# A change to a kernel

A Trainium2 kernel in raw Bass. Each change is traced through the code before it is run; then its result is given, and at the end why.

## The inputs

From the reference program:

~~~python
kernel_name = 'mk_macaron_d1_jaxref_r2_a7ff87'
~~~

The reference program's inputs, by name, type and shape:

~~~text
L0_attn_x: float32 [1, 4096, 1024]
L0_attn_W_in: float32 [2048, 1024]
L0_attn_conv_w: float32 [1024, 4]
L0_attn_conv_b: float32 [1024]
L0_attn_W_xproj: float32 [96, 1024]
L0_attn_W_dt: float32 [1024, 64]
L0_attn_b_dt: float32 [1024]
L0_attn_A_log: float32 [1024, 16]
L0_attn_Dskip: float32 [1024]
L0_attn_W_out: float32 [1024, 1024]
L0_ffn_weight: float32 [1024, 1024]
L0_ffn_bias: float32 [1024]
~~~

## The kernel

This version passes the check below. Parts that the changes do not touch are left out, as marked.

~~~python
from contextlib import ExitStack
import concourse.bass as bass
from concourse import mybir
ALU = mybir.AluOpType
ACT = mybir.ActivationFunctionType
AX_X = mybir.AxisListType.X
F32 = mybir.dt.float32
F16 = mybir.dt.float16
I32 = mybir.dt.int32
RADD = bass.bass_isa.ReduceOp.add
RABSMAX = bass.bass_isa.ReduceOp.absmax
P = 128
L, D = 4096, 1024
NS = 16
R = 64
G = D // P
HALF = 512
T1 = 512
# ... lines 19 to 24 stand in the diff
WS = 8192.0
YS = 16.0
EXPONENT = 0x7F800000
# ... lines 28 to 31 left out
def wait(eng, sem, count):
    if isinstance(count, int) and count <= 0:
        return
    eng.wait_ge(sem, count)
def wait_alone(eng, sem, count):
    if not isinstance(count, int):
        eng.wait_ge(sem, 1)
    wait(eng, sem, count)
def row_stats(dve, nc, row, stats, mv, vn, idle, chain, ready, read, k):
    for h in range(2):
        ins = nc.vector.bn_stats(stats[:, 6 * h:6 * h + 6], row[:, h * HALF:(h + 1) * HALF])
    ins.then_inc(chain, 1)
# ... lines 44 to 48 left out
    nc.vector.tensor_scalar(vn[:, 0:1], mv[:, 1:2], EPS, 1.0 / (XS * XS), ALU.add, ALU.mult)
    nc.vector.tensor_scalar(vn[:, 1:2], mv[:, 0:1], -1.0, None, ALU.mult).then_inc(ready, 1)
def row_scale(pool, nc, vn, minus_half, sn, ready, chain, done, used, k):
    wait(pool, ready, k + 1)
    wait(pool, used, k)
# ... lines 54 to 60 stand in the diff
        wx = sb("wx", [P, G, R + 2 * NS])
        wdt = sb("wdt", [R, D])
        half_bias = sb("half_bias", [P, D])
        conv_w = sb("conv_w", [P, G, 4])
        conv_b = sb("conv_b", [P, G])
        dt_b = sb("dt_b", [P, G])
        dskip = sb("dskip", [P, D])
        wu = [wu_all[:, 0], wu_all[:, 1]]
        xin = [sb(f"xin{i}", [P, D]) for i in range(2)]
# ... lines 70 to 76 stand in the diff
        u = [sb(f"u{i}", [P, G, T1]) for i in range(2)]
        late = sb("late", [P, 4 * 2 * T1])
        y0 = [late[:, i * 2 * T1:(i + 1) * 2 * T1].rearrange("p (t n) -> p t n", t=TT1) for i in range(2)]
        rel = [late[:, (4 + i) * T1:(5 + i) * T1] for i in range(2)]
        ex = [late[:, (6 + i) * T1:(7 + i) * T1] for i in range(2)]
        w_parts = [late[:, i * 4 * T1:(i + 1) * 4 * T1].bitcast(F16).rearrange("p (a k m) -> p a k m", a=2, k=2)
                   for i in range(2)]
        late2 = sb("late2", [P, 4 * T1])
        lg = [late2[:, i * T1:(i + 1) * T1] for i in range(2)]
        dtu = [late2[:, (2 + i) * T1:(3 + i) * T1] for i in range(2)]
        w_stage = [u[1][:, 0:4, :].rearrange("p g t -> p (g t)"), u[1][:, 4:8, :].rearrange("p g t -> p (g t)"), late2[:]]
        ffn_stage = wu_all.rearrange("p a k m -> p (a k m)").bitcast(F32)
        xdbl = sb("xdbl", [R + 2 * NS, T1])
        ct = sb("ct", [P, TT1, NS])
# ... lines 91 to 101 left out
        def bank(name, shape=(P, HALF)):
            return ctx.enter_context(nc.psum_tensor(name, list(shape), F32))
        p_tr = [bank(f"p_tr{i}") for i in range(2)]
        p_ffn = [bank(f"p_ffn{i}") for i in range(2)]
        p_u = [bank(f"p_u{i}") for i in range(2)]
        p_s = [bank(f"p_s{i}") for i in range(2)]
# ... lines 108 to 115 left out
        xb_done, x1_done = sem("xb_done"), sem("x1_done")
        x1_stored = [sem(f"x1_stored{i}") for i in range(2)]
        ln_chain = [sem(f"ln{i}_chain") for i in range(2)]
        stats_ready = [sem(f"stats{i}_ready") for i in range(2)]
        pow_done = [sem(f"pow{i}_done") for i in range(2)]
        scale_ready = [sem(f"scale{i}_ready") for i in range(2)]
        xn_done = [sem(f"xn{i}_done") for i in range(2)]
        tr_full = [[sem(f"tr{n}_full{i}") for i in range(2)] for n in range(2)]
# ... lines 124 to 126 left out
        xz_stored = [sem(f"xz_stored{i}") for i in range(2)]
        u_full, up_done, conv_chain, conv_done = sem("u_full"), sem("up_done"), sem("conv_chain"), sem("conv_done")
        silu_done = sem("silu_done")
        s_full = [sem(f"s_full{i}") for i in range(2)]
        s_free = [sem(f"s_free{i}") for i in range(2)]
        y0_stored = [sem(f"y0_stored{i}") for i in range(2)]
        b_stored, ct_stored = sem("b_stored"), sem("ct_stored")
        hb_stored = sem("half_bias_stored")
        abs_done, exp_done, ln_done = sem("abs_done"), sem("exp_done"), sem("ln_done")
# ... lines 136 to 141 stand in the diff
        NU = len(units) // 2
        def last(k):
            return isinstance(k, int) and k + 1 >= L // P
        def s_units(j, phase, kinds="xycd"):
            before = sum(per_phase[j][:phase]) + sum(sum(n) for n in per_phase[:j])
            return [(v, *units[v]) for v in range(before, before + per_phase[j][phase]) if units[v][0] in kinds]
# ... lines 148 to 151 left out
        def unit_at(d, kind, g):
            v = units.index((kind, g))
            return v % 2, d * NU + v // 2 + 1
# ... lines 155 to 158 left out
        def had_u(i, j):
            before = i if j else i - 1
            return not isinstance(i, int) or 0 <= before < C1
        ITEMS, PER_STEP = 24, 3
        def w_items(i, j):
            if not isinstance(i, int) or i > 0:
# ... lines 165 to 181 stand in the diff
            for j in range(TT1):
                step(-1, 1, j, True, False, False)
            for j in range(TT1):
                step(0, 0, j, True, True, False)
            for i in range(1, C1 - 1):
                for j in range(TT1):
                    step(i, i % 2, j, True, True, True)
            tail()
        with nc.Block() as block:
            @block.sync
            def _(sp):
# ... lines 193 to 220 left out
                with nc.allow_non_contiguous_dma(reason="small constants"):
# ... lines 222 to 225 left out
                    load_w(t)
                def s_stores(d, j, phase):
# ... lines 228 to 253 stand in the diff
                    for a in range(2):
                        sp.dma_start(dram["xz"][bass.ds(i * 2, 2), a].rearrange("h p n -> p h n"),
                                     xz[par][:, a].rearrange("p h k t -> p h (k t)")).then_inc(xz_stored[par], 16)
                def tail():
# ... lines 258 to 265 stand in the diff
                        s_stores(i - 1, j, 0)
                        s_stores(i - 1, j, 1)
                    for t, m, q, split in w_items(i, j):
                        if split and m:
# ... lines 270 to 273 left out
                    if k == 2:
                        sp.wait_ge(const_done, 1)
                        sp.dma_start(dram["hb"], half_bias[:]).then_inc(hb_stored, 16)
                    if f_on:
                        wait_alone(sp, x1_done, k * 2 + 2)
                        sp.dma_start(dram["x1"][bass.ds(k * P, P), :], x1[j % 2][:]).then_inc(x1_stored[j % 2], 16)
# ... lines 280 to 343 left out
            def _(act):
# ... lines 345 to 349 left out
                def high(n, k, dst, b):
                    wait(act, tr_full[n][b], k + 1)
                    nc.scalar.activation(dst, p_tr[b][:].rearrange("p (g t) -> p g t", g=4), ACT.Copy).then_inc(hi_done[n][b], 1)
                def u_work(i, g):
                    q = i * G + g
                    wait(act, u_full, q + 1)
                    wait(act, conv_done, q - 1)
                    nc.scalar.activation(up[g % 2][:, 3:3 + T1], p_u[g % 2][:], ACT.Copy,
                                         scale=consts["u_scale"]).then_inc(up_done, 1)
                def silu(i, par, g):
                    q = i * G + g
                    wait(act, conv_done, q + 1)
                    if g == 0:
                        wait(act, dtu_done, (i - 1) * G)
                        b, m = unit_at(i - 2, "y", G - 1)
                        wait(act, s_full[b], m)
                    nc.scalar.activation(u[par][:, g, :], acc[g % 2][:], ACT.Silu).then_inc(silu_done, 1)
                def s_work(d, j, phase):
                    for unit in s_units(j, phase, "xd"):
# ... lines 369 to 379 stand in the diff
                            softplus_ln(d, g)
# ... lines 381 to 401 stand in the diff
                    wait(act, exp_done, d * G + g + 1)
                    nc.scalar.activation(log, mag, ACT.Ln, bias=1.0).then_inc(ln_done, 1)
                def tail():
                    for b in range(2):
# ... lines 406 to 425 stand in the diff
                    nc.scalar.mul(half_bias[:], half_bias[:], 0.5).then_inc(const_done, 1)
                    for h in range(4):
                        act.wait_ge(tern_step, 1 + h)
                        nc.scalar.activation(tern[:, 2 * h:2 * h + 2, :].rearrange("p k m -> p (k m)"),
                                             ffn_stage[:, h * 2 * D:(h + 1) * 2 * D], ACT.Copy, bias=-ROUND
# ... lines 431 to 443 left out
                def step(i, par, j, f_on, u_on, s_on):
                    k = (i + 1) * TT1 + j
                    before = (i if j else i - 1, (2 * j - 1) % G)
                    if turned(k, f_on):
                        f, jj, into = (i + 1, j - 1, xz[1 - par]) if j else (i, TT1 - 1, xz[par])
# ... lines 449 to 485 left out
            def _(dve):
# ... lines 487 to 490 left out
                def conv(i, g):
                    q = i * G + g
                    src, dst = up[g % 2], acc[g % 2]
                    nc.vector.tensor_copy(src[:, 0:3], halo[:, g, :]).then_inc(conv_chain, 1)
                    wait(dve, conv_chain, q * 4 + 1)
                    wait(dve, up_done, q + 1)
                    wait(dve, silu_done, q - 1)
                    nc.vector.tensor_scalar(dst[:], src[:, 0:T1], conv_w[:, g, 0:1], conv_b[:, g:g + 1],
                                            ALU.mult, ALU.add).then_inc(conv_chain, 1)
                    for tap in (1, 2):
                        wait(dve, conv_chain, q * 4 + 1 + tap)
                        nc.vector.scalar_tensor_tensor(out=dst[:], in0=src[:, tap:tap + T1], scalar=conv_w[:, g, tap:tap + 1],
                                                       in1=dst[:], op0=ALU.mult, op1=ALU.add).then_inc(conv_chain, 1)
                    nc.vector.tensor_copy(halo[:, g, :], src[:, T1:T1 + 3])
                    wait(dve, conv_chain, q * 4 + 4)
                    nc.vector.scalar_tensor_tensor(out=dst[:], in0=src[:, 3:3 + T1], scalar=conv_w[:, g, 3:4],
                                                   in1=dst[:], op0=ALU.mult, op1=ALU.add).then_inc(conv_done, 1)
                def s_work(d, dpar, j, phase):
                    for unit in s_units(j, phase, "cy") + s_units_before(j, phase):
# ... lines 510 to 530 stand in the diff
                        wait(dve, exp_done, q + 1)
                        nc.vector.tensor_scalar(res[:], mag, 1.0, -1.0, ALU.add, ALU.add).then_inc(sp_chain, 1)
                        wait(dve, sp_chain, q * 3 + 1)
                        nc.vector.tensor_tensor(res[:], mag, res[:], ALU.subtract).then_inc(sp_chain, 1)
                        wait(dve, ln_done, q + 1)
                        wait(dve, sp_chain, q * 3 + 2)
                        nc.vector.tensor_tensor(res[:], log, res[:], ALU.add).then_inc(sp_chain, 1)
                        wait(dve, sp_chain, q * 3 + 3)
                        wait(dve, dtu_done, q - 1)
                        wait(dve, dt_stored[g % 2], (d * (G // 2) + g // 2) * 32)
                        nc.vector.tensor_tensor(dt[g % 2][:], res[:], pos, ALU.add).then_inc(dt_done, 1)
                def tail():
                    for b in range(2):
                        hi, lo = (xz[LPAR][:, a, 1, 4 * b:4 * b + 4, P:2 * P] for a in range(2))
# ... lines 545 to 561 stand in the diff
                    ins_.then_inc(w_small, 1)
                    dve.wait_ge(w_small, steps[0])
# ... lines 564 to 665 left out
            def _(pe):
                def turn(n, k):
                    wait(pe, xn_done[n], k + 1)
                    for b in range(2):
# ... lines 670 to 674 left out
                        for q in range(4):
                            g = 4 * b + q
                            mm = nc.tensor.transpose(p_tr[b][:, q * P:(q + 1) * P], xn[n][:, g * P:(g + 1) * P], ident[:])
                        mm.then_inc(tr_full[n][b], 1)
                def ffn(k):
                    wait(pe, x1_done, k * 2)
                    for h in range(2):
                        for g in range(G):
# ... lines 683 to 686 left out
                            for a in range(2):
                                mm = nc.tensor.matmul(p_ffn[h][:], xt[:, a, g, :], tern[:, g, h * HALF:(h + 1) * HALF],
                                                      start=(g == 0 and a == 0), stop=(g == G - 1 and a == 1))
                        mm.then_inc(ffn_full, 1)
                def u_product(i, par, g):
                    wait(pe, up_done, i * G + g - 1)
                    n = 0
                    for kk in range(G):
                        for wa, xa in ((0, 0), (0, 1), (1, 0)):
                            mm = nc.tensor.matmul(p_u[g % 2][:].rearrange("p (h t) -> p h t", h=2),
                                                  wu[wa][:, kk, g * P:(g + 1) * P], xz[par][:, xa, :, kk, :],
                                                  start=(n == 0), stop=(n == 3 * G - 1))
                            n += 1
                    mm.then_inc(u_full, 1)
                def s_work(d, dpar, j, phase):
# ... lines 702 to 709 stand in the diff
                            for q in range(G):
                                wait(pe, silu_done, d * G + q + 1)
                                mm = nc.tensor.matmul(ps[0:R + 2 * NS, :], wx[:, q, :], u[dpar][:, q, :],
                                                      start=(q == 0), stop=(q == G - 1))
                        if kind == "y":
                            wait(pe, silu_done, d * G + g + 1)
# ... lines 716 to 744 stand in the diff
                        turn(1, k - 1)
                    if f_on:
# ... lines 747 to 749 left out
                    if u_on:
                        if j == 0:
                            for b in range(2):
                                wait(pe, tr_split[1][b], i * TT1 + TT1)
# ... lines 754 to 761 left out
                        u_product(i, par, 2 * j + 1)
                    if s_on:
# ... lines 764 to 770 stand in the diff
        wz = sb("wz", [P, 2, G, D], F16)
        wo = sb("wo", [P, 2, G, D], F16)
        carry = sb("carry", [P, NS, G])
# ... lines 774 to 785 stand in the diff
        xz = sb("xz_2", [P, 2, G, T2], F16)
        x1 = [sb(f"x1_2{t}", [P, D]) for t in range(TT2)]
        q = [sb(f"q{i}", [P, HALF]) for i in range(2 * TT2)]
        tokt = sb("tokt", [P, 2, G, P], F16)
        minus_ident = sb("minus_ident", [P, P], F16)
        xn = sb("xn_2", [P, D])
        y2 = sb("y2", [P, D])
# ... lines 793 to 796 left out
        def banks(name, n, shape=(P, HALF)):
            return [ctx.enter_context(nc.psum_tensor(f"{name}{i}", list(shape), F32)) for i in range(n)]
        p_da = banks("p_da", 2)
        p_ht = banks("p_ht", TT2, (P, D))
        p_g = banks("p_g", 2)
# ... lines 802 to 813 stand in the diff
        last_kept = sem("last_h_kept")
        ht_full = [sem(f"ht_full{t}") for t in range(TT2)]
# ... lines 816 to 822 left out
        ln_chain, stats_ready, pow_done, scale_ready, xn_done = (
# ... lines 824 to 872 left out
        with nc.Block() as block:
            @block.sync
            def _(sp):
                def load_scan(c, par):
                    for t in range(TT2):
                        wait(sp, y_added[t], (c - 1) * NS)
                    with nc.allow_non_contiguous_dma(reason="64 bytes a token"):
                        sp.dma_start(ct[par][:], dram["ct"][bass.ds(c * T2, T2), :].rearrange("(t p) n -> p t n", p=P)
                                     ).then_inc(ct_loaded[par], 16)
                def load_dtu(c, f):
# ... lines 883 to 895 stand in the diff
                        b, m = place(c - 1, "t", 1, 1)
                        wait_alone(sp, g_full[b], m + 1)
                    for t in range(TT2):
                        sp.dma_start(y[par][t][:], dram["y0"][bass.ds(c * T2 + t * P, P), :]).then_inc(y_loaded[par], 16)
# ... lines 900 to 906 stand in the diff
                    if not (isinstance(c, int) and c == 0):
                        b, m = place(c - 1, "z", 0, 1)
                        wait_alone(sp, g_full[b], m + 1)
                    for a in range(2):
                        sp.dma_start(xz[:, a].rearrange("p k t -> p (k t)"),
                                     dram["xz"][bass.ds(c, 1), a].rearrange("c p n -> p (c n)")).then_inc(xz_loaded, 16)
                def load_x1(c, t):
# ... lines 914 to 916 left out
                    sp.dma_start(x1[t][:], dram["x1"][bass.ds(c * T2 + t * P, P), :]).then_inc(x1_loaded[t], 16)
                def load_edge(c):
# ... lines 919 to 921 left out
                    with nc.allow_non_contiguous_dma(reason="a column"):
                        sp.dma_start(edge_dt[:, 0, :], dram["dt"][bass.ds(c, 1)].rearrange(
                            "c p g t -> p (c g) t")[:, :, 0]).then_inc(edge_loaded, 16)
# ... lines 925 to 935 stand in the diff
                    load_xz(0)
                def store(c, t, x):
                    b, m = place(c + 1 + t, "f", t, x)
                    wait(sp, g_free[b], m + 1)
                    sp.dma_start(out[bass.ds(c * T2 + t * P, P), x * HALF:(x + 1) * HALF],
                                 x1[t][:, x * HALF:(x + 1) * HALF]).then_inc(o_stored[t][x], 16)
# ... lines 942 to 978 left out
            def _(pool):
                def edge_argument(c, par):
                    wait(pool, edge_loaded, c * 16)
                    nc.gpsimd.tensor_tensor(factor[par][:], edge_dt[:].to_broadcast([P, NS, G]),
                                            neg_a[:].rearrange("p g n -> p n g"), ALU.mult).then_inc(edge_arg, 1)
# ... lines 984 to 986 left out
                def times_b(i, par, n):
                    if n % NB == 0:
                        wait(pool, b_loaded[n // NB % 2], (i * (NS // NB // 2) + n // NB // 2 + 1) * 16)
                    state = dbu[n % 2]
                    for f in range(2):
                        k = 2 * i + f
# ... lines 993 to 999 stand in the diff
                    wait(pool, carry_done, (i - 1) * 2 + n // (NS // 2) + 1)
                    nc.gpsimd.tensor_tensor(state[:, :, 0], state[:, :, 0], carry[:, n, :], ALU.add).then_inc(dbu_done, 1)
                def carry_over(c, cpar, half):
# ... lines 1003 to 1005 left out
                    nc.gpsimd.tensor_tensor(carry[:, of, :], last_h[:, of, :], factor[1 - cpar][:, of, :],
                                            ALU.mult).then_inc(carry_done, 1)
                def add_part(c, cpar, n):
                    into, sums, done = (y[cpar][1], Y_SUM, y_summed[cpar]) if n in Y_SUM else (y2, Y2_SUM, y2_summed)
                    wait(pool, y_added[1], c * NS + n + 1)
                    if sums.index(n):
                        wait(pool, *summed(c, sums[sums.index(n) - 1]))
                    pool.dma_start(into[:], part[part_of(c, n) % 3][:], accum_op=ALU.add).then_inc(done, 16)
                def merge(c, cpar):
                    wait(pool, *summed(c, Y2_SUM[-1]))
                    wait(pool, *summed(c, Y_SUM[Y_SUM.index(MERGE) - 1]))
# ... lines 1017 to 1352 left out
def macaron_block(nc, ins, out):
    dram = {
        "x1": nc.dram_tensor("x1_scratch", [L, D], F32, kind="Internal").ap(),
        "xz": nc.dram_tensor("xz_scratch", [C2, 2, P, G * T2], F16, kind="Internal").ap(),
        "y0": nc.dram_tensor("y0_scratch", [L, D], F32, kind="Internal").ap(),
        "dt": nc.dram_tensor("dt_scratch", [C2, P, G, T2], F32, kind="Internal").ap(),
        "dtu": nc.dram_tensor("dtu_scratch", [C2, P, G, T2], F32, kind="Internal").ap(),
        "b": nc.dram_tensor("b_scratch", [C2, NS, T2], F32, kind="Internal").ap(),
        "hb": nc.dram_tensor("half_bias_scratch", [P, D], F32, kind="Internal").ap(),
        "ct": nc.dram_tensor("ct_scratch", [L, NS], F32, kind="Internal").ap(),
    }
    split = [nc.dram_tensor(f"{n}_split", [P, 2 * G * D], F16, kind="Internal").ap() for n in ("wz", "wo")]
    with ExitStack() as ctx:
        def sem(name):
            return ctx.enter_context(nc.semaphore(name))
        tern = ctx.enter_context(nc.sbuf_tensor("tern", [P, G, D], F16))
        ident = ctx.enter_context(nc.sbuf_tensor("ident", [P, P], F32))
# ... lines 1370 to 1378 stand in the diff
    import concourse.bacc as bacc
    from concourse.bass_utils import run_bass_kernel_spmd
    arrays = {"x": L0_attn_x.reshape(L, D), "W_ffn": L0_ffn_weight.T, "bias": L0_ffn_bias, "W_in": L0_attn_W_in.T,
# ... lines 1382 to 1386 left out
    ins = {n: nc.dram_tensor("in_" + n, list(a.shape), mybir.dt.from_np(a.dtype), kind="ExternalInput").ap()
# ... lines 1388 to 1392 left out
~~~

## The check

Each version is built for the chip and then run in the instruction-level simulator with its race detector on. The run must end, and the outputs must be finite and agree with the reference within bounds. A version can fail by a data race, a semaphore race, a deadlock, NaN or inf, wrong values, a read of memory that it has not written, or a refusal by the build. The simulator fills memory that was never written with NaN and refuses most reads of bytes that still belong to an earlier tile.

## Change 1, to the kernel above

~~~diff
--- before.py
+++ after.py
@@ -19,6 +19,8 @@
 C1 = L // T1
 TT1 = T1 // P
 T2 = 256
+NB = 2
+NR = 6
 C2 = L // T2
 TT2 = T2 // P
 XS = 512.0
@@ -54,7 +56,7 @@
     nc.gpsimd.tensor_tensor(sn[:, 0:1], vn[:, 0:1], minus_half, ALU.pow).then_inc(chain, 1)
     wait(pool, chain, k + 1)
     nc.gpsimd.tensor_tensor(sn[:, 1:2], vn[:, 1:2], sn[:, 0:1], ALU.mult).then_inc(done, 1)
-def first_pass(nc, sem, ins, tern, wu_all, consts, neg_a, ident, split_dram, dram):
+def first_pass(nc, sem, ins, tern, wu_all, consts, neg_a, ident, split_dram, dram, ahead):
     with ExitStack() as ctx:
         def sb(name, shape, dt=F32):
             return ctx.enter_context(nc.sbuf_tensor(name, shape, dt))
@@ -70,7 +72,8 @@
         x1 = [sb(f"x1_{i}", [P, D]) for i in range(2)]
         xn = [sb(f"xn{i}", [P, D]) for i in range(2)]
         xt = sb("xt", [P, 2, G, P], F16)
-        xz = [sb(f"xz{i}", [P, 2, 2, G, T2], F16) for i in range(2)]
+        xz_shared = ahead["tile"][:].bitcast(F16).rearrange("p (a h k t) -> p a h k t", a=2, h=2, k=G)
+        xz = [xz_shared, sb("xz1", [P, 2, 2, G, T2], F16)]
         up = [sb(f"up{i}", [P, T1 + 3]) for i in range(2)]
         acc = [sb(f"acc{i}", [P, T1]) for i in range(2)]
         halo = sb("halo", [P, G, 3])
@@ -136,6 +139,7 @@
         sp_chain, dt_done, dtu_done = sem("softplus_chain"), sem("dt_done"), sem("dtu_done")
         dt_stored = [sem(f"dt_stored{i}") for i in range(2)]
         a_done = sem("a_done")
+        last_full, last_free = ([sem(f"last_d{n}{i}") for i in range(4)] for n in ("_full", "_free"))
         units = [("y", 0), ("x", 0), ("y", 1), ("c", 0), ("d", 0), ("y", 2), ("d", 1), ("y", 3), ("d", 2), ("d", 3),
                  ("y", 4), ("d", 4), ("y", 5), ("d", 5), ("y", 6), ("d", 6), ("d", 7), ("y", 7)]
         per_phase = [(1, 1, 1, 1), (1, 1, 1, 2), (1, 1, 1, 1), (1, 2, 1, 1)]
@@ -165,17 +169,23 @@
                 return []
             first = ((i + 1) * TT1 + j) * PER_STEP
             return [(t, t // 8, t % 4, t % 8 >= 4) for t in range(first, first + PER_STEP)]
-        BEATS = [(0, 1), (2, 3, 4), (5, 6), (7, 8), (9, 10), (11, 12), (13, 14), (15, 16, 17)]
         LAST, LPAR = C1 - 1, (C1 - 1) % 2
-        last_rel = rel + [xin[0][:, 0:T1], xin[0][:, T1:2 * T1]]
-        last_ex = ex + [xin[1][:, 0:T1], xin[1][:, T1:2 * T1]]
-        last_lg = lg + [xn[0][:, 0:T1], xn[0][:, T1:2 * T1]]
-        def beat_units(b, kinds):
-            return [(v, *units[v]) for v in BEATS[b] if units[v][0] in kinds]
+        spare = [t[:, h * T1:(h + 1) * T1] for t in (*xin, *xn, *x1) for h in range(2)]
+        last_rel, last_ex, last_lg = (old + spare[4 * k:4 * k + 4] for k, old in enumerate((rel, ex, lg)))
+        GROUPS = [(0, 1, 2), (3, 4, 5), (6, 7)]
+        p_d = [*p_ffn, *p_tr]
+        on_p_s = [("y", 0), ("y", 1), ("x", 0), ("c", 0)] + [("y", g) for g in range(2, G)]
         def softplus_ring(d, g):
             if d == LAST:
-                return last_rel[g % 4], last_ex[g % 4], last_lg[g % 4]
+                return last_rel[g % 6], last_ex[g % 6], last_lg[g % 6]
             return rel[g % 2], ex[g % 2], lg[g % 2]
+        def bank_of(d, v, kind, g):
+            if d < LAST:
+                return p_s[v % 2], s_full[v % 2], s_free[v % 2], d * NU + v // 2 + 1
+            if kind == "d":
+                return p_d[g % 4], last_full[g % 4], last_free[g % 4], g // 4 + 1
+            v = on_p_s.index((kind, g))
+            return p_s[v % 2], s_full[v % 2], s_free[v % 2], d * NU + v // 2 + 1
         def drive(eng, step, prologue, tail):
             if prologue:
                 prologue()
@@ -228,26 +238,27 @@
                     for unit in s_units(j, phase, "xcy") + s_units_before(j, phase):
                         s_store(d, *unit)
                 def s_store(d, v, kind, g):
-                        if kind == "x":
-                            wait_alone(sp, s_free[v % 2], d * NU + v // 2 + 1)
-                            sp.dma_start(dram["b"][bass.ds(d * 2, 2)].rearrange("h n t -> n h t"),
-                                         xdbl[R:R + NS, :].rearrange("n (h t) -> n h t", h=2)).then_inc(b_stored, 16)
-                        if kind == "c":
-                            wait_alone(sp, s_free[v % 2], d * NU + v // 2 + 1)
-                            with nc.allow_non_contiguous_dma(reason="64 bytes a token"):
-                                sp.dma_start(dram["ct"][bass.ds(d * T1, T1), :].rearrange("(t p) n -> p t n", p=P),
-                                             ct[:]).then_inc(ct_stored, 16)
-                        if kind == "y" and g % 2:
-                            wait_alone(sp, s_free[v % 2], d * NU + v // 2 + 1)
-                            sp.dma_start(dram["y0"][bass.ds(d * T1, T1), (g - 1) * P:(g + 1) * P].rearrange(
-                                "(t p) n -> p t n", p=P), y0[g // 2 % 2]).then_inc(y0_stored[g // 2 % 2], 16)
-                        if kind == "d":
-                            wait_alone(sp, dt_done, d * G + g + 1)
-                            wait_alone(sp, dtu_done, d * G + g + 1)
-                            for name, tile in (("dt", dt), ("dtu", dtu)):
-                                sp.dma_start(dram[name][bass.ds(d * 2, 2), :, g].rearrange("h p t -> p h t"),
-                                             tile[g % 2][:].rearrange("p (h t) -> p h t", h=2)
-                                             ).then_inc(dt_stored[g % 2], 16)
+                    _, _, free, count = bank_of(d, v, kind, g)
+                    if kind == "x":
+                        wait_alone(sp, free, count)
+                        sp.dma_start(dram["b"][bass.ds(d * 2, 2)].rearrange("h n t -> n h t"),
+                                     xdbl[R:R + NS, :].rearrange("n (h t) -> n h t", h=2)).then_inc(b_stored, 16)
+                    if kind == "c":
+                        wait_alone(sp, free, count)
+                        with nc.allow_non_contiguous_dma(reason="64 bytes a token"):
+                            sp.dma_start(dram["ct"][bass.ds(d * T1, T1), :].rearrange("(t p) n -> p t n", p=P),
+                                         ct[:]).then_inc(ct_stored, 16)
+                    if kind == "y" and g % 2:
+                        wait_alone(sp, free, count)
+                        sp.dma_start(dram["y0"][bass.ds(d * T1, T1), (g - 1) * P:(g + 1) * P].rearrange(
+                            "(t p) n -> p t n", p=P), y0[g // 2 % 2]).then_inc(y0_stored[g // 2 % 2], 16)
+                    if kind == "d":
+                        wait_alone(sp, dt_done, d * G + g + 1)
+                        wait_alone(sp, dtu_done, d * G + g + 1)
+                        for name, tile in (("dt", dt), ("dtu", dtu)):
+                            sp.dma_start(dram[name][bass.ds(d * 2, 2), :, g].rearrange("h p t -> p h t"),
+                                         tile[g % 2][:].rearrange("p (h t) -> p h t", h=2)
+                                         ).then_inc(dt_stored[g % 2], 16)
                 def store_xz(i, par):
                     for b in range(2):
                         wait_alone(sp, tr_split[1][b], (i + 1) * TT1)
@@ -258,8 +269,21 @@
                     store_xz(LAST, LPAR)
                     for v, (kind, g) in enumerate(units):
                         s_store(LAST - 1, v, kind, g)
-                    for v in (1, 2, 3, 7, 4, 6, 12, 8, 9, 11, 13, 17, 15, 16):
-                        s_store(LAST, v, *units[v])
+                    load_ahead()
+                    for kind, g in (("y", 1), ("x", 0), ("c", 0), ("y", 3), ("y", 5), ("d", 0), ("d", 1), ("d", 2), ("y", 7),
+                                    ("d", 3), ("d", 4), ("d", 5), ("d", 6), ("d", 7)):
+                        s_store(LAST, 0, kind, g)
+                def load_ahead():
+                    wait(sp, u_full, LAST * G)
+                    wait(sp, xz_stored[1 - LPAR], 32 * C1 // 2)
+                    wait(sp, b_stored, 16)
+                    for b in range(2):
+                        wait(sp, dt_stored[b], 32 * G // 2)
+                    ahead["load_b"](sp)
+                    for f in range(2):
+                        ahead["load_dtu"](sp, f)
+                        ahead["load_dt"](sp, 2 * f)
+                        ahead["load_dt"](sp, 2 * f + 1)
                 def step(i, par, j, f_on, u_on, s_on):
                     k = (i + 1) * TT1 + j
                     if s_on:
@@ -369,11 +393,12 @@
                         s_unit(d, *unit)
                 def s_unit(d, v, kind, g):
                         if kind == "x":
-                            wait(act, s_full[v % 2], d * NU + v // 2 + 1)
+                            bank, full, free, count = bank_of(d, v, kind, g)
+                            wait(act, full, count)
                             wait(act, b_stored, d * 16)
                             b, m = unit_at(d - 1, "d", G - 1)
                             wait(act, s_full[b], m)
-                            nc.scalar.activation(xdbl[:], p_s[v % 2][0:R + 2 * NS, :], ACT.Copy).then_inc(s_free[v % 2], 1)
+                            nc.scalar.activation(xdbl[:], bank[0:R + 2 * NS, :], ACT.Copy).then_inc(free, 1)
                         if kind == "d":
                             relu_abs(d, v, g)
                             softplus_exp(d, v, g)
@@ -381,21 +406,25 @@
                 def relu_abs(d, v, g):
                     q = d * G + g
                     into, mag, _ = softplus_ring(d, g)
-                    wait(act, s_full[v % 2], d * NU + v // 2 + 1)
-                    wait(act, dt_done, q - 3 if d == LAST and g >= 4 else q - 1)
+                    bank, full, free, count = bank_of(d, v, "d", g)
+                    wait(act, full, count)
+                    wait(act, dt_done, q - 5 if d == LAST and g >= 6 else q - 1)
                     if d == 0:
                         act.wait_ge(w_item_done, ITEMS)
                         for b in range(2):
                             act.wait_ge(parts_stored[b], 16 * 4)
                     if d == LAST and g == 2:
                         act.wait_ge(xb_done, L // P)
-                        act.wait_ge(stats_ready[0], L // P)
-                        act.wait_ge(tr_full[0][1], L // P)
-                    nc.scalar.activation(into, p_s[v % 2][:], ACT.Relu, bias=dt_b[:, g:g + 1])
-                    nc.scalar.activation(mag, p_s[v % 2][:], ACT.Abs, bias=dt_b[:, g:g + 1]).then_inc(s_free[v % 2], 1)
+                        for n in range(2):
+                            act.wait_ge(stats_ready[n], L // P)
+                            act.wait_ge(tr_full[n][1], L // P)
+                            act.wait_ge(x1_stored[n], 16 * (L // P) // 2)
+                    nc.scalar.activation(into, bank[:], ACT.Relu, bias=dt_b[:, g:g + 1])
+                    nc.scalar.activation(mag, bank[:], ACT.Abs, bias=dt_b[:, g:g + 1]).then_inc(free, 1)
                 def softplus_exp(d, v, g):
                     mag = softplus_ring(d, g)[1]
-                    wait(act, s_free[v % 2], d * NU + v // 2 + 1)
+                    _, _, free, count = bank_of(d, v, "d", g)
+                    wait(act, free, count)
                     nc.scalar.activation(mag, mag, ACT.Exp, scale=-1.0).then_inc(exp_done, 1)
                 def softplus_ln(d, g):
                     _, mag, log = softplus_ring(d, g)
@@ -406,20 +435,30 @@
                         high(1, L // P - 1, xz[LPAR][:, 0, 1, 4 * b:4 * b + 4, P:2 * P], b)
                     u_work(LAST - 1, G - 1)
                     silu(LAST - 1, 1 - LPAR, G - 1)
-                    for b in range(G):
+                    s_unit(LAST - 1, 1, "x", 0)
+                    u_work(LAST, 0)
+                    silu(LAST, LPAR, 0)
+                    for b in (1, 3, 5, 7):
+                        pair = [(units.index(("d", g)), g) for g in (b - 1, b)]
                         u_work(LAST, b)
-                        for unit in beat_units(b, "xd"):
-                            s_unit(LAST - 1, *unit)
-                        silu(LAST, LPAR, b)
-                    s_unit(LAST, units.index(("x", 0)), "x", 0)
-                    for g in range(0, G, 2):
-                        pair = [(units.index(("d", g + k)), g + k) for k in range(2)]
-                        for v, gg in pair:
-                            relu_abs(LAST, v, gg)
-                        for v, gg in pair:
-                            softplus_exp(LAST, v, gg)
-                        for v, gg in pair:
-                            softplus_ln(LAST, gg)
+                        relu_abs(LAST - 1, *pair[0])
+                        if b < G - 1:
+                            u_work(LAST, b + 1)
+                        relu_abs(LAST - 1, *pair[1])
+                        for v, g in pair:
+                            softplus_exp(LAST - 1, v, g)
+                        for v, g in pair:
+                            softplus_ln(LAST - 1, g)
+                        for k in range(b, min(b + 2, G)):
+                            silu(LAST, LPAR, k)
+                    s_unit(LAST, 0, "x", 0)
+                    for group in GROUPS:
+                        for g in group:
+                            relu_abs(LAST, 0, g)
+                        for g in group:
+                            softplus_exp(LAST, 0, g)
+                        for g in group:
+                            softplus_ln(LAST, g)
                 def prologue():
                     normalise(0, xin[0][:], 0)
                     act.wait_ge(const_loaded, 16 * 8)
@@ -510,21 +549,22 @@
                         s_unit(d, *unit)
                 def s_unit(d, v, kind, g):
                     q = d * G + g
+                    bank, full, free, count = bank_of(d, v, kind, g)
                     if kind == "c":
-                        wait(dve, s_full[v % 2], d * NU + v // 2 + 1)
+                        wait(dve, full, count)
                         wait(dve, ct_stored, d * 16)
-                        nc.vector.tensor_copy(ct[:], p_s[v % 2][:, 0:TT1 * P].rearrange(
-                            "p (t n) -> p t n", t=TT1)[:, :, R + NS:R + 2 * NS]).then_inc(s_free[v % 2], 1)
+                        nc.vector.tensor_copy(ct[:], bank[:, 0:TT1 * P].rearrange(
+                            "p (t n) -> p t n", t=TT1)[:, :, R + NS:R + 2 * NS]).then_inc(free, 1)
                     if kind == "y":
-                        wait(dve, s_full[v % 2], d * NU + v // 2 + 1)
+                        wait(dve, full, count)
                         wait(dve, y0_stored[g // 2 % 2], (d * 2 + g // 4) * 16)
                         if d == 0:
                             for b in range(2):
                                 dve.wait_ge(parts_stored[b], 16 * 4)
                         nc.vector.tensor_tensor(y0[g // 2 % 2][:, :, (g % 2) * P:(g % 2 + 1) * P],
-                                                p_s[v % 2][:].rearrange("p (t n) -> p t n", t=TT1),
+                                                bank[:].rearrange("p (t n) -> p t n", t=TT1),
                                                 dskip[:, g * P:(g + 1) * P].unsqueeze(1).to_broadcast([P, TT1, P]),
-                                                ALU.mult).then_inc(s_free[v % 2], 1)
+                                                ALU.mult).then_inc(free, 1)
                     if kind == "d":
                         pos, mag, log = softplus_ring(d, g)
                         wait(dve, dt_done, q)
@@ -545,17 +585,19 @@
                         low(1, L // P - 1, hi, lo, b)
                     conv(LAST - 1, G - 1)
                     s_unit(LAST - 1, 0, "y", 0)
-                    for b in range(G):
+                    conv(LAST, 0)
+                    for b in (1, 3, 5, 7):
                         conv(LAST, b)
-                        if b:
-                            for unit in beat_units(b - 1, "d"):
-                                s_unit(LAST - 1, *unit)
-                            for unit in beat_units(b, "cy"):
-                                s_unit(LAST - 1, *unit)
-                    for unit in beat_units(G - 1, "d"):
-                        s_unit(LAST - 1, *unit)
-                    for v in (0, 2, 3, 5, 7, 4, 6, 10, 12, 8, 9, 14, 11, 13, 17, 15, 16):
-                        s_unit(LAST, v, *units[v])
+                        for v in {1: (2, 3, 5), 3: (7,), 5: (10, 12), 7: (14,)}[b]:
+                            s_unit(LAST - 1, v, *units[v])
+                        if b < G - 1:
+                            conv(LAST, b + 1)
+                        for g in (b - 1, b):
+                            s_unit(LAST - 1, units.index(("d", g)), "d", g)
+                    s_unit(LAST - 1, 17, "y", 7)
+                    for kind, g in (("y", 0), ("y", 1), ("c", 0), ("y", 2), ("y", 3), ("y", 4), ("y", 5), ("d", 0), ("d", 1),
+                                    ("d", 2), ("y", 6), ("y", 7), ("d", 3), ("d", 4), ("d", 5), ("d", 6), ("d", 7)):
+                        s_unit(LAST, 0, kind, g)
                 steps = [0]
                 def link(ins_):
                     steps[0] += 1
@@ -702,8 +744,8 @@
                     for unit in s_units(j, phase):
                         s_unit(d, dpar, *unit)
                 def s_unit(d, dpar, v, kind, g):
-                        wait(pe, s_free[v % 2], d * NU + v // 2)
-                        ps = p_s[v % 2]
+                        ps, full, free, count = bank_of(d, v, kind, g)
+                        wait(pe, free, count - 1)
                         if kind == "x":
                             if isinstance(d, int) and d == 0:
                                 pe.wait_ge(const_loaded, 16 * 8)
@@ -716,29 +758,34 @@
                             for t in range(TT1):
                                 mm = nc.tensor.transpose(ps[:, t * P:(t + 1) * P], u[dpar][:, g, t * P:(t + 1) * P], ident[:])
                         if kind == "c":
-                            wait(pe, s_free[x_bank], d * NU + x_nth)
+                            _, _, x_free, x_count = bank_of(d, 1, "x", 0)
+                            wait(pe, x_free, x_count)
                             for t in range(TT1):
                                 mm = nc.tensor.transpose(ps[:, t * P:t * P + R + 2 * NS], xdbl[:, t * P:(t + 1) * P],
                                                          ident[0:R + 2 * NS, 0:R + 2 * NS])
                         if kind == "d":
-                            wait(pe, s_free[x_bank], d * NU + x_nth)
+                            _, _, x_free, x_count = bank_of(d, 1, "x", 0)
+                            wait(pe, x_free, x_count)
                             mm = nc.tensor.matmul(ps[:], wdt[:, g * P:(g + 1) * P], xdbl[0:R, :], start=True, stop=True)
-                        mm.then_inc(s_full[v % 2], 1)
-                x_bank, x_nth = unit_at(0, "x", 0)
+                        mm.then_inc(full, 1)
                 def prologue():
                     pe.wait_ge(ident_step, 3)
                     turn(0, 0)
                 def tail():
                     turn(1, L // P - 1)
                     s_unit(LAST - 1, 1 - LPAR, 0, "y", 0)
+                    s_unit(LAST - 1, 1 - LPAR, 1, "x", 0)
                     for b in range(2):
                         wait(pe, tr_split[1][b], L // P)
+                    after = {1: (2, 3, 4), 2: (5, 6), 3: (7, 8), 4: (9, 10), 5: (11, 12), 6: (13, 14), 7: (15, 16, 17)}
                     for b in range(G):
                         u_product(LAST, LPAR, b)
-                        for unit in beat_units(b, "xycd")[0 if b else 1:]:
-                            s_unit(LAST - 1, 1 - LPAR, *unit)
-                    for v, (kind, g) in enumerate(units):
-                        s_unit(LAST, LPAR, v, kind, g)
+                        for v in after.get(b, ()):
+                            s_unit(LAST - 1, 1 - LPAR, v, *units[v])
+                    wait(pe, x1_done, 2 * (L // P))
+                    for kind, g in (("y", 0), ("y", 1), ("x", 0), ("c", 0), ("d", 0), ("d", 1), ("d", 2), ("y", 2), ("d", 3),
+                                    ("y", 3), ("y", 4), ("d", 4), ("d", 5), ("y", 5), ("d", 6), ("d", 7), ("y", 6), ("y", 7)):
+                        s_unit(LAST, LPAR, 0, kind, g)
                 def step(i, par, j, f_on, u_on, s_on):
                     k = (i + 1) * TT1 + j
                     if turned(k, f_on):
@@ -764,7 +811,7 @@
                         s_work(i - 1, 1 - par, j, 2)
                         s_work(i - 1, 1 - par, j, 3)
                 drive(pe, step, prologue, tail)
-def second_pass(nc, sem, ins, tern, consts, neg_a, ident, split_dram, dram, out):
+def second_pass(nc, sem, ins, tern, consts, neg_a, ident, split_dram, dram, ahead, out):
     with ExitStack() as ctx:
         def sb(name, shape, dt=F32):
             return ctx.enter_context(nc.sbuf_tensor(name, shape, dt))
@@ -774,12 +821,10 @@
         last_h = sb("last_h", [P, NS, G])
         edge_dt = sb("edge_dt", [P, 1, G])
         factor = [sb(f"carry_factor{i}", [P, NS, G]) for i in range(2)]
-        NR = 6
-        dt = [sb(f"dt_{k}", [P, 2, T2]) for k in range(NR)]
-        dtu = [sb(f"dtu_{k}", [P, G // 2, T2]) for k in range(3)]
+        dt = ahead["dt"] + [sb(f"dt_{k}", [P, 2, T2])[:] for k in range(4, NR)]
+        dtu = ahead["dtu"] + [sb("dtu_2", [P, G // 2, T2])[:]]
         ct = [sb(f"ct_{i}", [P, TT2, NS]) for i in range(2)]
-        NB = 2
-        bb = [sb(f"bb{i}", [P, NB, T2]) for i in range(2)]
+        bb = [ahead["bb"], sb("bb1", [P, NB, T2])[:]]
         dbu = [sb(f"dbu{i}", [P, G, T2]) for i in range(2)]
         h = [sb(f"h{i}", [P, G, T2]) for i in range(2)]
         y = [[sb(f"y{i}{t}", [P, D]) for t in range(TT2)] for i in range(2)]
@@ -802,12 +847,10 @@
         w_loaded = [sem("wz_loaded"), sem("wo_loaded")]
         carry_set, da_zeroed, product_done = sem("carry_set"), sem("da_zeroed"), sem("product_done")
         edge_loaded, edge_arg, edge_done = sem("edge_loaded"), sem("edge_arg"), sem("edge_done")
-        dt_loaded = [sem(f"dt2_pair_loaded{k}") for k in range(NR)]
-        dtu_loaded = [sem(f"dtu2_half_loaded{k}") for k in range(3)]
+        dt_loaded, dtu_loaded, b_loaded = ahead["dt_loaded"], ahead["dtu_loaded"], ahead["b_loaded"]
         ct_loaded = [sem(f"ct2_loaded{i}") for i in range(2)]
         y_summed, y2_summed = [sem(f"y{i}_part_summed") for i in range(2)], sem("y2_part_summed")
         y_loaded = [sem(f"y2_loaded{i}") for i in range(2)]
-        b_loaded = [sem(f"b2_loaded{i}") for i in range(2)]
         xz_loaded = sem("xz2_loaded")
         x1_loaded = [sem(f"x1_2_loaded{t}") for t in range(TT2)]
         da_done, dbu_done, scan_done, carry_done = (sem(n) for n in ("da_done", "dbu_done", "scan_done", "carry_done"))
@@ -883,13 +926,13 @@
                     k = 2 * c + f
                     if k >= 3:
                         wait(sp, product_done, ((k - 3) // 2 * NS + NS - 1) * 2 + (k - 3) % 2 + 1)
-                    sp.dma_start(dtu[k % 3][:], dram["dtu"][bass.ds(c, 1), :, 4 * f:4 * f + 4].rearrange(
+                    sp.dma_start(dtu[k % 3], dram["dtu"][bass.ds(c, 1), :, 4 * f:4 * f + 4].rearrange(
                         "c p g t -> p (c g) t")).then_inc(dtu_loaded[k % 3], 16)
                 def load_dt(c, p):
                     k = 4 * c + p
                     if k >= NR:
                         wait(sp, da_done, ((k - NR) // 4 * NS + NS - 1) * 4 + (k - NR) % 4 + 1)
-                    sp.dma_start(dt[k % NR][:], dram["dt"][bass.ds(c, 1), :, 2 * p:2 * p + 2].rearrange(
+                    sp.dma_start(dt[k % NR], dram["dt"][bass.ds(c, 1), :, 2 * p:2 * p + 2].rearrange(
                         "c p g t -> p (c g) t")).then_inc(dt_loaded[k % NR], 16)
                 def load_y(c, par):
                     if not (isinstance(c, int) and c < 2):
@@ -900,7 +943,7 @@
                 def load_b(c, n):
                     wait_alone(sp, dbu_done, c * NS + n - NB)
                     s = n // NB % 2
-                    sp.dma_start(bb[s][:].rearrange("p n t -> p (n t)"),
+                    sp.dma_start(bb[s].rearrange("p n t -> p (n t)"),
                                  dram["b"].rearrange("c n t -> c (n t)")[bass.ds(c, 1), n * T2:(n + NB) * T2]
                                  .to_broadcast([P, NB * T2])).then_inc(b_loaded[s], 16)
                 def load_xz(c):
@@ -925,11 +968,6 @@
                 def load_w(k):
                     sp.dma_start((wz, wo)[k][:].rearrange("p a k m -> p (a k m)"), split_dram[k]).then_inc(w_loaded[k], 16)
                 def prologue():
-                    load_b(0, 0)
-                    for f in range(2):
-                        load_dtu(0, f)
-                        load_dt(0, 2 * f)
-                        load_dt(0, 2 * f + 1)
                     load_scan(0, 0)
                     load_edge(1)
                     load_y(0, 0)
@@ -993,7 +1031,7 @@
                         if n == 0:
                             wait(pool, dtu_loaded[k % 3], (k // 3 + 1) * 16)
                         wait(pool, scan_done, i * (NS * 4) + (n - 2) * 4 + 2 * f + 2)
-                        nc.gpsimd.tensor_tensor(state[:, 4 * f:4 * f + 4, :], dtu[k % 3][:],
+                        nc.gpsimd.tensor_tensor(state[:, 4 * f:4 * f + 4, :], dtu[k % 3],
                                                 bb[n // NB % 2][:, n % NB:n % NB + 1, :].to_broadcast([P, G // 2, T2]),
                                                 ALU.mult).then_inc(product_done, 1)
                     wait(pool, product_done, (i * NS + n + 1) * 2)
@@ -1370,9 +1408,28 @@
         c = ctx.enter_context(nc.sbuf_tensor("consts", [P, 8], F32))
         consts = {n: c[:, k:k + 1] for k, n in enumerate(("ffn_scale", "u_scale", "half_z", "out_scale", "minus_half"))}
         neg_a = ctx.enter_context(nc.sbuf_tensor("neg_a", [P, G, NS], F32))
+        tile = ctx.enter_context(nc.sbuf_tensor("shared", [P, 4 * D], F32))
+        bb0 = ctx.enter_context(nc.sbuf_tensor("bb0", [P, NB, T2], F32))
+        ahead = {"tile": tile, "bb": bb0[:],
+                 "dtu": [tile[:, f * D:(f + 1) * D].rearrange("p (g t) -> p g t", g=G // 2) for f in range(2)],
+                 "dt": [tile[:, 2 * D + k * HALF:2 * D + (k + 1) * HALF].rearrange("p (g t) -> p g t", g=2) for k in range(4)],
+                 "dt_loaded": [sem(f"dt2_pair_loaded{k}") for k in range(NR)],
+                 "dtu_loaded": [sem(f"dtu2_half_loaded{k}") for k in range(3)],
+                 "b_loaded": [sem(f"b2_loaded{i}") for i in range(2)]}
+        def first_b(sp):
+            sp.dma_start(ahead["bb"].rearrange("p n t -> p (n t)"),
+                         dram["b"].rearrange("c n t -> c (n t)")[0:1, 0:NB * T2].to_broadcast([P, NB * T2])
+                         ).then_inc(ahead["b_loaded"][0], 16)
+        def first_dtu(sp, f):
+            sp.dma_start(ahead["dtu"][f], dram["dtu"][0:1, :, 4 * f:4 * f + 4].rearrange("c p g t -> p (c g) t")
+                         ).then_inc(ahead["dtu_loaded"][f], 16)
+        def first_dt(sp, p):
+            sp.dma_start(ahead["dt"][p], dram["dt"][0:1, :, 2 * p:2 * p + 2].rearrange("c p g t -> p (c g) t")
+                         ).then_inc(ahead["dt_loaded"][p], 16)
+        ahead["load_b"], ahead["load_dtu"], ahead["load_dt"] = first_b, first_dtu, first_dt
         with nc.sbuf_tensor("wu", [P, 2, G, D], F16) as wu_t:
-            first_pass(nc, sem, ins, tern, wu_t[:], consts, neg_a, ident, split, dram)
-        second_pass(nc, sem, ins, tern, consts, neg_a, ident, split, dram, out)
+            first_pass(nc, sem, ins, tern, wu_t[:], consts, neg_a, ident, split, dram, ahead)
+        second_pass(nc, sem, ins, tern, consts, neg_a, ident, split, dram, ahead, out)
 def kernel(L0_attn_x, L0_attn_W_in, L0_attn_conv_w, L0_attn_conv_b, L0_attn_W_xproj, L0_attn_W_dt, L0_attn_b_dt,
            L0_attn_A_log, L0_attn_Dskip, L0_attn_W_out, L0_ffn_weight, L0_ffn_bias):
     import numpy as np
~~~

### Trace

1. The diff in order, no judgement.
 - NB, NR become module constants. `first_pass` takes `ahead`.
 - `xz[0]` becomes a fp16 view of `ahead["tile"]`; `xz[1]` stays its own tensor.
 - `last_full`/`last_free`: eight new semaphores. BEATS goes. Softplus rings for LAST grow from 4 to 6 slots, over xin, xn, x1. `p_d` takes banks p_ffn and p_tr; `bank_of` picks bank, semaphores and count.
 - SP: `s_store` uses `bank_of`; `load_ahead` added to the tail.
 - ACT: x, relu_abs and exp use `bank_of`; the dt_done count changes to `q - 5` for `g >= 6`; new waits on stats, tr_full and x1_stored; the tail is reordered, LAST in GROUPS of three.
 - DVE and PE: `bank_of`, new tail orders, and `wait(pe, x1_done, 2 * (L // P))`.
 - Second pass: dt[0..3], dtu[0..1], bb[0] and load semaphores come from `ahead`; the prologue loses its five first loads.
 - `macaron_block`: "shared", "bb0" and the three load helpers.

2. Shapes of the shared tile. `[P, 4*D]` fp32 is 16384 bytes a partition; as fp16 it has 8192 elements, and 2·2·8·256 = 8192. dtu takes columns 0..2047 (2 × 4·256), dt takes 2048..4095 (4 × 512). They fit without overlap. bb0 is 2·256 fp32. First-pass growth is 2 KiB; second-pass bytes move outwards. A full total cannot be formed, since lines 91 to 101 are left out.

3. Does `load_ahead` overwrite `xz[0]` too early? LAST = 7, LPAR = 1, so chunk 6 is the last in `xz[0]`. `wait(sp, u_full, LAST * G)` is 56, the products of chunks 0 to 6. `xz_stored[0]` at 128 is four chunks of two 16-increments. These two readers are closed. For the DRAM sources, `b_stored` 16 is chunk 0's store: ACT's `wait(act, b_stored, d * 16)` keeps store 1 behind it. `dt_stored[b]` 128 is four g of two DMAs; DVE waits for 128 before d = 1 writes the tile again. No later increment can fill these counts.

4. Do the removed prologue loads leave a consumer unfed? First loads are `load_b`, `load_dtu` f = 0, 1 and `load_dt` 0..3, on the same semaphores, each 16. Pool's `wait(pool, dtu_loaded[k % 3], (k // 3 + 1) * 16)` still sees 16 for k = 0 and 1. The helpers write the very views that `dt`, `dtu` and `bb` name. Closed.

5. Banks on p_s at LAST. NU = 9, so chunk 6 ends at 63 on either bank. `on_p_s` gives y0 bank 0 count 64, y1 bank 1 count 64, x bank 0 count 65, c bank 1 count 65, y2 bank 0 count 66, up to y7 bank 1 count 68. PE issues these in that same order and waits for count − 1. Closed. For p_d, `x1_done` at 64 releases p_ffn, by the pattern of `wait(pe, x1_done, k * 2)`; `tr_split[1][b]` at 32 releases p_tr. For g = 4..7 `last_free` must reach 1, after Abs of g − 4.

6. Does the new tail for chunk 6 close a cycle? First trip, b = 1: ACT runs u_work(7,1), relu d0, u_work(7,2), relu d1. d0 is unit 4, issued by PE after u_product 1 and unit 2's release; DVE reads unit 2 (y1) after conv(7,1), which needs up(7,1) and silu(6,7), already issued. u_work(7,2) needs u_product 2, behind units 2 to 4, and conv(7,0). DVE's conv(7,2) then needs silu(7,0), already issued. Middle, b = 5: unit 12 (y5) needs y4 read by DVE after conv(7,5); u_product 6 follows; conv(7,6) needs silu(7,4), issued at b = 3. Last, b = 7: relu d7 (unit 16, bank 0) needs y6, read after conv(7,7), which needs silu(7,5). relu d6 asks dt_done 48+6−1 = 53, the d4 of b = 5. No cycle here.

7. The LAST groups on ACT. The code is
 `for g in group: relu_abs(LAST, 0, g)`, then all `softplus_exp`, then all `softplus_ln`, with GROUPS[0] = (0, 1, 2). Inside relu_abs: `wait(act, dt_done, q - 5 if d == LAST and g >= 6 else q - 1)`. Values with q = 56 + g: g = 0 waits for 55, g = 1 for 56, g = 2 for 57.
 What raises dt_done? Only DVE's last line of a "d" unit, `.then_inc(dt_done, 1)`, once per unit; chunks 0 to 6 give 7·8 = 56. Thus 57 requires the unit d0 of chunk 7.

8. Can DVE finish that unit while ACT stands at g = 2? The unit runs `wait(dve, exp_done, q + 1)`, q = 56, so exp_done ≥ 57, and later `wait(dve, ln_done, q + 1)`. exp_done is raised by `softplus_exp`, once per d unit; chunks 0 to 6 give 56. The 57th is `softplus_exp(LAST, 0, 0)`, which stands behind relu_abs of g = 2 in ACT's stream. ACT waits for DVE's dt_done 57; DVE waits for ACT's exp_done 57. Pool cannot break this: dt_done comes from DVE. The Trainium skill states under PSUM that the ScalarE queue is strict FIFO, so the exp does not pass the wait.

9. Does the earlier form show the count to be harmless? The old pairs (0,1), (2,3) issued exp and ln of g = 0, 1 before relu of g = 2, so 57 and 58 were reachable; from g = 4 it waited for q − 3. With three to a group and six slots, the `q - 1` branch still covers g = 2 to 5. The conditional expression binds `d == LAST and g >= 6` as a whole, so g = 2 does take q − 1. `wait` only skips counts ≤ 0, so 57 is a real `wait_ge`.

10. Other places, briefly. relu g = 2 writes spare[0], part of xin[0]; xb_done, stats_ready, tr_full and x1_stored cover xin, xn and x1 users as printed. `mag` slots 2..5 are xn[0], xn[1] halves, named in the same waits. No earlier race shows in the printed lines; operand kinds are those of the old code.

11. Weighing. The cycle of steps 7 and 8 is independent of schedule: ACT stops before the first exp of chunk 7 and DVE, PE and SP stop after it. A refusal for space or for the semaphore total cannot be derived from the printed lines. The forecast is that the simulation runs through chunk 6 and then stalls.

Verdict before the run: it deadlocks (chance of passing: 4 in 100).

### Result

The version deadlocked.

~~~text
DeadlockException: Deadlock detected!
simulate(): machine quiescent with 7 timeline(s) still parked — deadlock:
  Core 0: ACT waits for DVE, DVE waits for ACT.
  Core 0: ACT is stuck at I-2731 (EventSemaphore, just after kernel.py:423): dt_done (Sem181) is 56 and must be >= 57. DVE I-5637 (TensorTensor, kernel.py:581) would add 1, but comes 5 instructions after I-5628, where DVE is stuck; 7 more instructions would add to it.
  Core 0: DVE is stuck at I-5628 (TensorScalarPtr, kernel.py:572): exp_done (Sem178) is 56 and must be >= 57. ACT I-2738 (Activation, kernel.py:428) would add 1, but comes 7 instructions after I-2731, where ACT is stuck; 7 more instructions would add to it.
  Core 0: PE is stuck at I-9906 (EventSemaphore, just before kernel.py:769): last_d_free2 (Sem192) is 0 and must be >= 1. ACT I-2736 (Activation, kernel.py:423) would add 1, but comes 5 instructions after I-2731, where ACT is stuck; 1 more instruction would add to it.
  Core 0: SP is stuck at I-646 (EventSemaphore, just before kernel.py:259): dt_done (Sem181) is 56 and must be >= 57. DVE I-5637 (TensorTensor, kernel.py:581) would add 1, but comes 5 instructions after I-5628, where DVE is stuck; 7 more instructions would add to it.
  Core 0: PL is stuck at I-1318 (EventSemaphore, just before kernel.py:337): dt_done (Sem181) is 56 and must be >= 57. DVE I-5637 (TensorTensor, kernel.py:581) would add 1, but comes 5 instructions after I-5628, where DVE is stuck; 7 more instructions would add to it.
~~~

## Trying a fix

Step 8 found it: ACT's dt_done wait for 57 is g = 2 of chunk 7, and DVE's exp_done wait for 57 needs the exp behind it. Slots 2 to 5 have no earlier softplus user, so `q - 5` must start at g = 2; g = 3 to 5 share the slip.

~~~diff
--- before.py
+++ after.py
@@ -409,5 +409,5 @@
                     bank, full, free, count = bank_of(d, v, "d", g)
                     wait(act, full, count)
-                    wait(act, dt_done, q - 5 if d == LAST and g >= 6 else q - 1)
+                    wait(act, dt_done, q - 5 if d == LAST and g >= 2 else q - 1)
                     if d == 0:
                         act.wait_ge(w_item_done, ITEMS)
~~~

For g = 2 to 5 the counts become 53 to 56, already reached; g = 0 and 1 keep 55 and 56 for slots last used by chunk 6, and g = 6 and 7 keep 57 and 58, whose exps and logs come in the first group. The waits on xin, xn and x1 users now run for the first time, as do the early loads and the second pass. A race or stall hidden there is the remaining risk, judged smaller than a pass. Chance of passing: 84 in 100.

The patched version passed the check.

The run confirms that the patched version passes; it was not run on a chip. The patch cures the fault and gives up no overlap or part of the change. Of g = 3 to 5, only g = 5 would also have stalled: its count 60 needs d3, whose exp is behind it, while 58 and 59 were reachable. "as do the early loads" is false: SP, stuck at chunk 7's d0 store, had passed `load_ahead()`.

## Why change 1 failed

A reuse wait on `dt_done` has to cover the last unit that used the same ring slot; a higher count is harmless to correctness only if it can be reached while ACT stands at the wait. The slot is taken as g % 6 in chunk 7, so the distance is six units from g = 6 on, and no earlier softplus unit holds slots 2 to 5. Before the change, groups of two put the needed exp and log ahead of the wait.

The cycle is in the program's own semaphore waits. The Trainium skill's hang-debugging page names unsatisfiable semaphore waits as a cause of hangs, so a chip would likely hang too; not run.

The trace in hindsight. The forecast was right. Steps 7 and 8 decided it, and step 9 correctly explains why the old pairs escaped.

Step 10 is right where it says "`mag` slots 2..5 are xn[0], xn[1] halves". `last_ex` is `ex + spare[4:8]`, and `spare` runs over `(*xin, *xn, *x1)` in halves, so spare[4:8] is the four xn halves. Step 1 is false where it says that the prologue loses "its five first loads": the five removed lines make seven loads, one of b, two of dtu and four of dt, as step 4 lists them. Step 2 leaves the space total open and step 10 rests on printed lines only; the build and the patched version's pass settle the space doubt.

To carry over. When a software-pipelined group or its ring grows, recompute the reuse wait for each member: a wait issued before the group's later stages must not need a result that depends on those stages.
